# A full raw-Bass GNN layer: counting sort of edges into node blocks, a pipelined gather / matmul / scatter loop, then batch norm and layer norm

A Trainium2 kernel in raw Bass, reviewed for correctness before it was run.

## The reference

~~~python
import numpy as np
import jax
import jax.numpy as jnp
def _softmax(x, axis=-1):
    return jax.nn.softmax(x, axis=axis)
def _gelu(x):
    return jax.nn.gelu(x, approximate=True)
def _silu(x):
    return jax.nn.silu(x)
def _sigmoid(x):
    return jax.nn.sigmoid(x)
def _layernorm(x, axis=-1, eps=1e-05):
    m = jnp.mean(x, axis=axis, keepdims=True)
    v = jnp.var(x, axis=axis, keepdims=True)
    return (x - m) / jnp.sqrt(v + eps)
def _scatter_add(tgt, idx, src, axis=0):
    return tgt.at[idx].add(src)
def _segment_sum(src, seg, n):
    return jax.ops.segment_sum(src, seg, n)
kernel_name = 'mk_gnn_resnorm_d1_gnn_r8_7d9113'
def setup_inputs(seed: int=0):
    np.random.seed(seed)
    _w = jnp.asarray
    def _rec_inputs():
        import jax
        import jax.numpy as jnp
        _gk = jax.random.key(seed)
        x = -0.000202 + 1 * jax.random.normal(jax.random.fold_in(_gk, 1), (6250, 128), jnp.float32)
        src = jax.random.randint(jax.random.fold_in(_gk, 2), (100000,), 0, 6250, jnp.int32)
        dst = jax.random.randint(jax.random.fold_in(_gk, 3), (100000,), 0, 6250, jnp.int32)
        _o = jnp.argsort(dst, stable=True)
        src = src[_o]
        dst = dst[_o]
        edge_attr_10 = 0.000254407 + 0.99978 * jax.random.normal(jax.random.fold_in(_gk, 11), (100000, 10), jnp.float32)
        return (x, src, dst, edge_attr_10)
    x, src, dst, edge_attr_10 = _rec_inputs()
    def _L0_gnn_setup():
        import jax, jax.numpy as jnp
        import numpy as np
        N_NODES = 6250
        N_EDGES = 100000
        NODE_DIM = 128
        EDGE_DIM = 10
        IN_DIM = 2 * NODE_DIM + EDGE_DIM
        BN_EPS = 1e-05
        key = jax.random.key(seed)
        ks = jax.random.split(key, 8)
        h = jax.random.normal(ks[0], (N_NODES, NODE_DIM), dtype=jnp.float32)
        edge_index = jax.random.randint(ks[1], (2, N_EDGES), 0, N_NODES, dtype=jnp.int64)
        edge_feat = jax.random.normal(ks[2], (N_EDGES, EDGE_DIM), dtype=jnp.float32)
        scale = 1.0 / np.sqrt(IN_DIM)
        gate_w = jax.random.normal(ks[3], (IN_DIM, NODE_DIM), dtype=jnp.float32) * scale
        gate_b = jax.random.normal(ks[4], (NODE_DIM,), dtype=jnp.float32) * scale
        cand_w = jax.random.normal(ks[5], (IN_DIM, NODE_DIM), dtype=jnp.float32) * scale
        cand_b = jax.random.normal(ks[6], (NODE_DIM,), dtype=jnp.float32) * scale
        bn_gamma = jnp.ones((NODE_DIM,), dtype=jnp.float32)
        bn_beta = jnp.zeros((NODE_DIM,), dtype=jnp.float32)
        return {'h': h, 'edge_index': edge_index, 'edge_feat': edge_feat, 'gate_w': gate_w, 'gate_b': gate_b, 'cand_w': cand_w, 'cand_b': cand_b, 'bn_gamma': bn_gamma, 'bn_beta': bn_beta}
    _L0_gnn_all = _L0_gnn_setup()
    _L0_gnn_in = {k: v for k, v in _L0_gnn_all.items() if k in ('gate_w', 'gate_b', 'cand_w', 'cand_b', 'bn_gamma', 'bn_beta')}
    del _L0_gnn_all
    return {'x': x, 'src': src, 'dst': dst, 'edge_attr_10': edge_attr_10, 'L0_gnn_gate_w': _L0_gnn_in['gate_w'], 'L0_gnn_gate_b': _L0_gnn_in['gate_b'], 'L0_gnn_cand_w': _L0_gnn_in['cand_w'], 'L0_gnn_cand_b': _L0_gnn_in['cand_b'], 'L0_gnn_bn_gamma': _L0_gnn_in['bn_gamma'], 'L0_gnn_bn_beta': _L0_gnn_in['bn_beta']}
def reference(x, src, dst, edge_attr_10, L0_gnn_gate_w, L0_gnn_gate_b, L0_gnn_cand_w, L0_gnn_cand_b, L0_gnn_bn_gamma, L0_gnn_bn_beta):
    import jax
    import jax.numpy as jnp
    def _L0_gnn_ref(h, edge_index, edge_feat, gate_w, gate_b, cand_w, cand_b, bn_gamma, bn_beta):
        import jax, jax.numpy as jnp
        import numpy as np
        N_NODES = 6250
        N_EDGES = 100000
        NODE_DIM = 128
        EDGE_DIM = 10
        IN_DIM = 2 * NODE_DIM + EDGE_DIM
        BN_EPS = 1e-05
        src = edge_index[0]
        dst = edge_index[1]
        z = jnp.concatenate([h[src], h[dst], edge_feat], axis=1)
        g = jax.nn.sigmoid(z @ gate_w + gate_b)
        c = jax.nn.softplus(z @ cand_w + cand_b)
        m = g * c
        agg = jax.ops.segment_sum(m, src, num_segments=h.shape[0])
        mean = jnp.mean(agg, axis=0)
        var = jnp.var(agg, axis=0)
        agg_bn = (agg - mean) * jax.lax.rsqrt(var + BN_EPS) * bn_gamma + bn_beta
        return jax.nn.softplus(h + agg_bn)
    edge_index = jnp.stack([src, dst])
    x = _layernorm(x + _L0_gnn_ref(x, edge_index, edge_attr_10, L0_gnn_gate_w, L0_gnn_gate_b, L0_gnn_cand_w, L0_gnn_cand_b, L0_gnn_bn_gamma, L0_gnn_bn_beta), axis=-1)
    return x
_drawn_inputs = setup_inputs
def setup_inputs(seed=0):
    import zlib
    import numpy as np
    out = dict(_drawn_inputs(seed))
    spreads = {'L0_gnn_bn_gamma': (1.0, 0.2), 'L0_gnn_bn_beta': (0.0, 0.1)}
    factors = {'L0_gnn_gate_b': 8.0, 'L0_gnn_cand_b': 8.0}
    for name, (base, spread) in spreads.items():
        noise = np.random.default_rng([zlib.crc32(name.encode()), seed]).standard_normal(out[name].shape)
        drawn = base * np.exp(spread * noise) if base else spread * noise
        out[name] = jnp.asarray(drawn.astype(out[name].dtype))
    for name, factor in factors.items():
        out[name] = (out[name] * factor).astype(out[name].dtype)
    return out
~~~

## The kernel

A first version; none has passed the check yet.

The kernel sorts the 100000 edges by 128-node source block with a counting sort on the chip. It scatters 12-word edge records to DRAM and then processes tiles of 128 edges that all belong to one block. Node projections are computed once: the source half stays in SBUF and is expanded by one-hot matmuls, while the destination half is gathered from DRAM. Gate and candidate are formed from Exp and Ln only, messages are summed with the same one-hot, and batch norm, softplus, the residual and layer norm finish in SBUF.

~~~python
from contextlib import ExitStack
import concourse.bass as bass
from concourse import mybir
P = 128
ALU = mybir.AluOpType
ACT = mybir.ActivationFunctionType
F32 = mybir.dt.float32
BF16 = mybir.dt.bfloat16
I32 = mybir.dt.int32
U32 = mybir.dt.uint32
AX_X = mybir.AxisListType.X
BN_EPS = 1e-5
LN_EPS = 1e-5
def gnn_kernel(nc, x, src, dst, edge_attr, gate_w, gate_b, cand_w, cand_b, gamma, beta, out):
    N, D = x.shape
    E, A = edge_attr.shape
    D2 = 2 * D
    NB = -(-N // P)
    LAST = N - (NB - 1) * P
    assert D == P and NB % 2 == 1 and NB % 7 == 0
    CH = 17
    EP = -(-E // (P * 2 * CH)) * 2 * CH
    TAIL = E - (P - 1) * EP
    assert 0 < TAIL <= EP
    STAGES = EP // CH
    COLS = [(0, 6 * CH), (6 * CH, EP)]
    REC = A + 2
    LO, DST = A, A + 1
    G = 4
    RING = 4
    OHR = 8
    tiles = (E + NB * (P - 1)) // P
    GROUPS = -(-tiles // (G * OHR)) * OHR
    T = GROUPS * G
    ITERS = GROUPS // OHR
    GROWS = G * P
    SPARE = T * P
    assert EP - TAIL <= P
    GH = G.bit_length() - 1
    FILL = 8
    FROWS = T // FILL
    NCH = 7
    CB = NB // NCH
    CW = CB * D
    with ExitStack() as ctx:
        def sb(name, shape, dt=F32):
            return ctx.enter_context(nc.sbuf_tensor(name, shape, dt))
        def psum(name, shape, dt=F32):
            return ctx.enter_context(nc.psum_tensor(name, shape, dt))
        def sem(name):
            return ctx.enter_context(nc.semaphore(name))
        records = nc.dram_tensor("records", [SPARE + GROWS * P // G, REC], F32, kind="Internal").ap()
        dst_table = nc.dram_tensor("dst_table", [NB * P, D2], F32, kind="Internal").ap()
        ident = sb("ident", [P, P])
        below = sb("below", [P, P])
        upto = sb("upto", [P, P])
        ones = sb("ones", [P, P])
        node_iota = sb("node_iota", [P, P])
        tile_iota = sb("tile_iota", [NB, T])
        w_src = sb("w_src", [P, D2])
        w_dst = sb("w_dst", [P, D2])
        w_edge = sb("w_edge", [A + 1, D2])
        gamma_row = sb("gamma_row", [1, D2])
        gb = sb("gb", [P, D2])
        src_i = sb("src_i", [P, EP], I32)
        dst_i = sb("dst_i", [P, EP], I32)
        lo_i = sb("lo_i", [P, EP], I32)
        lo_f = sb("lo_f", [P, EP])
        hi_f = sb("hi_f", [P, EP], BF16)
        eq = sb("eq", [P, EP], mybir.dt.int16)
        eqb = sb("eqb", [P, EP], BF16)
        cum = sb("cum", [P, EP])
        pos = sb("pos", [P, EP])
        row_i = sb("row_i", [P, EP], I32)
        count = sb("count", [P, NB])
        first = sb("first", [P, NB])
        total_f = sb("total_f", [NB, 1])
        total_i = sb("total_i", [NB, 1], I32)
        block_tiles = sb("block_tiles", [NB, 1])
        block_end = sb("block_end", [NB, 1])
        tiles_below = sb("tiles_below", [NB, NB])
        begun = sb("begun", [NB, T])
        tile_block = sb("tile_block", [1, T], I32)
        stage = sb("stage", [P, 2, CH, REC])
        stage_row = sb("stage_row", [P, 2, CH], I32)
        fill = sb("fill", [P, FROWS, REC])
        x_in = sb("x_in", [P, 2, D])
        x_t = sb("x_t", [P, 2, D])
        src_table = sb("src_table", [P, NB * D2])
        dst_out = sb("dst_out", [P, 2, D2])
        shared = sb("shared", [P, EP * A])
        attr = shared[:, :].rearrange("p (t a) -> p t a", a=A)
        rec = sb("rec", [P, RING, G, REC])
        dst_rows = sb("dst_rows", [P, RING, G, D2])
        hot = sb("hot", [P, OHR, G * P])
        hot_t = sb("hot_t", [P, 2, G * P])
        attr_t = sb("attr_t", [A + 1, 2, G * P])
        GW = G * D2
        z = shared[:, 0:2 * GW].rearrange("p (s w) -> p s w", s=2)
        neg = shared[:, 2 * GW:4 * GW].rearrange("p (s w) -> p s w", s=2)
        parts = shared[:, 4 * GW:6 * GW].rearrange("p (s w) -> p s w", s=2)
        message = shared[:, 6 * GW:7 * GW].rearrange("p (s w) -> p s w", s=2)
        assert 7 * GW <= EP * A
        agg = sb("agg", [P, NB * D])
        xs = src_table[:, 0:NB * D]
        sq = src_table[:, NB * D:2 * NB * D]
        mean = sb("mean", [P, D])
        rstd = sb("rstd", [P, D])
        node_mean = sb("node_mean", [P, NB])
        node_rstd = sb("node_rstd", [P, NB])
        z_ps = psum("z_ps", [P, 2, GW])
        hot_ps = psum("hot_ps", [P, G * P])
        attr_ps = psum("attr_ps", [P, G * P])
        sum_ps = psum("sum_ps", [P, 2, G * D])
        S = {}
        def mk(*names):
            for n in names:
                S[n] = sem(n)
            return [S[n] for n in names]
        (src_loaded, dst_loaded, attr_loaded, weights_loaded, consts_ready, seq_done) = mk(
            "src_loaded", "dst_loaded", "attr_loaded", "weights_loaded", "consts_ready", "seq_done")
        (cleared, src_split, counted, ranked, rows_ready, base_ps, base_step) = mk(
            "cleared", "src_split", "counted", "ranked", "rows_ready", "base_ps", "base_step")
        (filled, staged, tile_blocks_ready, gb_ps, gb_ready) = mk(
            "filled", "staged", "tile_blocks_ready", "gb_ps", "gb_ready")
        scattered = [sem(f"scattered{i}") for i in range(2)]
        x_loaded = [sem(f"x_loaded{i}") for i in range(2)]
        dst_stored = [sem(f"dst_stored{i}") for i in range(2)]
        (x_turned, x_t_ready, table_ps, table_out) = mk("x_turned", "x_t_ready", "table_ps", "table_out")
        rec_loaded = [sem(f"rec_loaded{i}") for i in range(RING)]
        gathered = [sem(f"gathered{i}") for i in range(RING)]
        (hot_ready, turned, hot_t_ready, z_done, z_added, neg_ready, logs_ready, parts_ready, gate_ready,
         message_ready, summed, agg_added) = mk(
            "hot_ready", "turned", "hot_t_ready", "z_done", "z_added", "neg_ready", "logs_ready", "parts_ready",
            "gate_ready", "message_ready", "summed", "agg_added")
        (xs_loaded, col_sum, mean_ready, centered, squared, sq_sum, var_ready, std_ready, f_neg, f_log, f_y,
         f_sq, f_rstd, f_out, out_stored, nstep) = mk(
            "xs_loaded", "col_sum", "mean_ready", "centered", "squared", "sq_sum", "var_ready", "std_ready", "f_neg",
            "f_log", "f_y", "f_sq", "f_rstd", "f_out", "out_stored", "nstep")
        def after(eng, semaphore, value):
            if not isinstance(value, int) or value > 0:
                eng.wait_ge(semaphore, value)
        def steps(eng, lag, step):
            for u in range(OHR):
                step(0, u)
            with eng.Fori(1, ITERS) as it:
                for u in range(OHR):
                    step(it * OHR, u)
            for u in range(lag):
                step(GROUPS, u)
        def live(base, u, lag):
            return not isinstance(base, int) or 0 <= base + u - lag < GROUPS
        def fills(base, u, lag, inc):
            return base * (inc // RING) + ((u - lag) // RING + 1) * inc
        block = ctx.enter_context(nc.Block())
        @block.sync
        def _(sp):
            sp.wait_ge(cleared, 1)
            sp.dma_start(src_i[0:P - 1, :], src[0:(P - 1) * EP].rearrange("(p t) -> p t", t=EP)).then_inc(src_loaded, 16)
            sp.dma_start(src_i[P - 1:P, 0:TAIL], src[(P - 1) * EP:E].rearrange("(p t) -> p t", p=1)).then_inc(src_loaded, 16)
            def table_block(nb, b, rows=P):
                after(sp, x_turned, nb - 1)
                sp.dma_start(x_in[0:rows, b, :], x[bass.ds(nb * P, rows), :]).then_inc(x_loaded[b], 16)
            def table_store(nb, b):
                sp.wait_ge(table_out, nb * 2 + 2)
                sp.dma_start(dst_table[bass.ds(nb * P, P), :], dst_out[:, b, :]).then_inc(dst_stored[b], 16)
            table_block(0, 0)
            table_block(1, 1)
            sp.wait_ge(cleared, 4)
            sp.dma_start(dst_i[0:P - 1, :], dst[0:(P - 1) * EP].rearrange("(p t) -> p t", t=EP)).then_inc(dst_loaded, 16)
            sp.dma_start(dst_i[P - 1:P, 0:TAIL], dst[(P - 1) * EP:E].rearrange("(p t) -> p t", p=1)).then_inc(dst_loaded, 16)
            sp.dma_start(shared[0:P - 1, :], edge_attr[0:(P - 1) * EP, :].rearrange("(p t) a -> p (t a)", t=EP)).then_inc(attr_loaded, 16)
            sp.dma_start(shared[P - 1:P, 0:TAIL * A], edge_attr[(P - 1) * EP:E, :].rearrange("(p t) a -> p (t a)", p=1)).then_inc(attr_loaded, 16)
            with sp.Fori(0, (NB - 3) // 2) as i:
                table_block(i * 2 + 2, 0)
                table_store(i * 2, 0)
                table_block(i * 2 + 3, 1)
                table_store(i * 2 + 1, 1)
            table_block(NB - 1, 0, LAST)
            table_store(NB - 3, 0)
            table_store(NB - 2, 1)
            table_store(NB - 1, 0)
            for i in range(2):
                sp.wait_ge(scattered[i], 16 * EP // 2)
            rec_in = records[0:SPARE, :].rearrange("(g p j) c -> g p (j c)", p=P, j=G)
            def load_records(base, u):
                g, r = base + u, u % RING
                after(sp, z_added, g - RING + 1)
                sp.dma_start(rec[:, r, :, :].rearrange("p j c -> p (j c)"),
                             rec_in[bass.ds(g, 1)].rearrange("g p w -> (g p) w")).then_inc(rec_loaded[r], 16)
            steps(sp, 0, load_records)
            sp.wait_ge(z_done, GROUPS)
            sp.dma_start(xs[:, 0:(NB - 1) * D].rearrange("p (b d) -> p b d", d=D),
                         x[0:(NB - 1) * P, :].rearrange("(b p) d -> p b d", p=P)).then_inc(xs_loaded, 16)
            sp.dma_start(xs[0:LAST, (NB - 1) * D:NB * D], x[(NB - 1) * P:N, :]).then_inc(xs_loaded, 16)
            for c in range(NCH):
                sp.wait_ge(f_out, c + 1)
                b0, b1 = c * CB, min((c + 1) * CB, NB - 1)
                sp.dma_start(out[b0 * P:b1 * P, :].rearrange("(b p) d -> p b d", p=P),
                             agg[:, b0 * D:b1 * D].rearrange("p (b d) -> p b d", d=D)).then_inc(out_stored, 16)
            sp.dma_start(out[(NB - 1) * P:N, :], agg[0:LAST, (NB - 1) * D:NB * D]).then_inc(out_stored, 16)
            sp.wait_ge(out_stored, 16 * (NCH + 1))
            for b in range(2):
                sp.wait_ge(dst_stored[b], 16 * ((NB + 1 - b) // 2))
        @block.gpsimd
        def _(pool):
            pool.iota(node_iota[:, :], pattern=[[1, P]], base=0, channel_multiplier=0,
                      allow_small_or_imprecise_dtypes=True).then_inc(consts_ready, 1)
            pool.iota(tile_iota[:, :], pattern=[[1, T]], base=0, channel_multiplier=0,
                      allow_small_or_imprecise_dtypes=True).then_inc(consts_ready, 1)
            pool.iota(pos[:, :], pattern=[[1, EP]], base=SPARE - TAIL, channel_multiplier=0,
                      allow_small_or_imprecise_dtypes=True).then_inc(consts_ready, 1)
            pool.memset(ones[:, :], 1.0).then_inc(consts_ready, 1)
            pool.memset(attr_t[:, :, :], 1.0).then_inc(consts_ready, 1)
            pool.wait_ge(consts_ready, 5)
            pool.affine_select(out=ident[:, :], in_=ones[:, :], compare_op=ALU.is_equal, fill=0.0, base=0,
                               pattern=[[-1, P]], channel_multiplier=1).then_inc(consts_ready, 1)
            pool.affine_select(out=below[:, :], in_=ones[:, :], compare_op=ALU.is_gt, fill=0.0, base=0,
                               pattern=[[1, P]], channel_multiplier=-1).then_inc(consts_ready, 1)
            pool.affine_select(out=upto[:, :], in_=ones[:, :], compare_op=ALU.is_ge, fill=0.0, base=0,
                               pattern=[[1, P]], channel_multiplier=-1).then_inc(consts_ready, 1)
            pool.wait_ge(filled, 16 * FILL)
            with pool.Fori(0, STAGES // 2) as i:
                for h in range(2):
                    pool.wait_ge(staged, i * 8 + (h * 4 + 4))
                    for c in range(CH):
                        pool.indirect_dma_start(
                            out=records, out_offset=bass.IndirectOffsetOnAxis(ap=stage_row[:, h, c:c + 1], axis=0),
                            in_=stage[:, h, c, :], in_offset=None).then_inc(scattered[h], 16)
            for b in range(2):
                pool.wait_ge(dst_stored[b], 16 * ((NB + 1 - b) // 2))
            def gather(g, r, it):
                pool.wait_ge(rec_loaded[r], it)
                for j in range(G):
                    pool.indirect_dma_start(
                        out=dst_rows[:, r, j, :], out_offset=None, in_=dst_table,
                        in_offset=bass.IndirectOffsetOnAxis(ap=rec[:, r, j, DST:DST + 1].bitcast(I32), axis=0),
                    ).then_inc(gathered[r], 16)
            with pool.Fori(0, GROUPS // RING) as it:
                for r in range(RING):
                    gather(it * RING + r, r, it * 16 + 16)
        @block.scalar
        def _(act):
            for k, (w, b) in enumerate(((gate_w, gate_b), (cand_w, cand_b))):
                cols = slice(k * D, (k + 1) * D)
                act.dma_start(w_src[:, cols], w[0:D, :]).then_inc(weights_loaded, 16)
                act.dma_start(w_dst[:, cols], w[D:2 * D, :]).then_inc(weights_loaded, 16)
                act.dma_start(w_edge[0:A, cols], w[2 * D:2 * D + A, :]).then_inc(weights_loaded, 16)
                act.dma_start(w_edge[A:A + 1, cols], b.rearrange("(a d) -> a d", a=1)).then_inc(weights_loaded, 16)
            act.dma_start(gamma_row[:, 0:D], gamma.rearrange("(a d) -> a d", a=1)).then_inc(weights_loaded, 16)
            act.dma_start(gamma_row[:, D:D2], beta.rearrange("(a d) -> a d", a=1)).then_inc(weights_loaded, 16)
            act.wait_ge(cleared, 2)
            rec_fill = records[0:SPARE, :].rearrange("(i p r) c -> i p (r c)", p=P, r=FROWS)
            for i in range(FILL):
                act.dma_start(rec_fill[i], fill[:, :, :].rearrange("p r c -> p (r c)")).then_inc(filled, 16)
            def evacuate(nb, b, stored, rows=P):
                act.wait_ge(x_turned, nb + 1)
                nc.scalar.copy(x_t[:, b, 0:rows], hot_ps[:, b * P:b * P + rows]).then_inc(x_t_ready, 1)
                act.wait_ge(table_ps, nb + 1)
                nc.scalar.copy(src_table[:, bass.ds(nb * D2, D2)], z_ps[:, b, 0:D2]).then_inc(table_out, 1)
                after(act, dst_stored[b], stored)
                nc.scalar.copy(dst_out[:, b, :], z_ps[:, b, 512:512 + D2]).then_inc(table_out, 1)
            evacuate(0, 0, 0)
            evacuate(1, 1, 0)
            with act.Fori(1, (NB - 1) // 2) as i:
                evacuate(i * 2, 0, i * 16)
                evacuate(i * 2 + 1, 1, i * 16)
            evacuate(NB - 1, 0, NB // 2 * 16, LAST)
            act.wait_ge(dst_loaded, 32)
            act.wait_ge(attr_loaded, 32)
            def stage_columns(t0, h, i):
                after(act, scattered[h], i * (16 * CH))
                cols = bass.ds(t0, CH)
                nc.scalar.copy(stage[:, h, :, 0:A], attr[:, cols, :]).then_inc(staged, 1)
                nc.scalar.copy(stage[:, h, :, LO:LO + 1].rearrange("p t c -> p (t c)"), lo_f[:, cols]).then_inc(staged, 1)
                nc.scalar.copy(stage[:, h, :, DST:DST + 1].bitcast(I32).rearrange("p t c -> p (t c)"),
                               dst_i[:, cols]).then_inc(staged, 1)
                nc.scalar.copy(stage_row[:, h, :], row_i[:, cols]).then_inc(staged, 1)
            act.wait_ge(rows_ready, 1)
            first_stages = COLS[0][1] // CH
            for k in range(first_stages):
                stage_columns(k * CH, k % 2, k // 2)
            act.wait_ge(rows_ready, 2)
            with act.Fori(first_stages // 2, STAGES // 2) as i:
                for h in range(2):
                    stage_columns(i * (2 * CH) + h * CH, h, i)
            def step(base, u):
                s = base + u
                if live(base, u, 1):
                    act.wait_ge(turned, s)
                    after(act, z_done, s - 2)
                    b = (u - 1) % 2
                    nc.scalar.copy(hot_t[:, b, :], hot_ps[:, :])
                    nc.scalar.copy(attr_t[0:A, b, :], attr_ps[0:A, :]).then_inc(hot_t_ready, 1)
                if live(base, u, 3):
                    b = (u - 3) % 2
                    act.wait_ge(neg_ready, s - 2)
                    nc.scalar.activation(neg[:, b, :], neg[:, b, :], ACT.Exp).then_inc(logs_ready, 1)
                    act.wait_ge(logs_ready, s * 2 - 5)
                    nc.scalar.activation(neg[:, b, :], neg[:, b, :], ACT.Ln, bias=1.0).then_inc(logs_ready, 1)
                if live(base, u, 4):
                    b = (u - 4) % 2
                    act.wait_ge(parts_ready, s - 3)
                    gate = parts[:, b, :].rearrange("p (j d) -> p j d", d=D2)[:, :, 0:D]
                    nc.scalar.activation(gate, gate, ACT.Exp).then_inc(gate_ready, 1)
            steps(act, 4, step)
            for c in range(NCH):
                act.wait_ge(centered, c + 1)
                if c == 0:
                    act.wait_ge(col_sum, 1)
                nc.scalar.activation(sq[:, c * CW:(c + 1) * CW], agg[:, c * CW:(c + 1) * CW], ACT.Square).then_inc(squared, 1)
            act.wait_ge(var_ready, 1)
            nc.scalar.activation(rstd[:, :], rstd[:, :], ACT.Sqrt).then_inc(std_ready, 1)
            for c in range(NCH):
                part = sq[:, c * CW:(c + 1) * CW]
                act.wait_ge(f_neg, c + 1)
                nc.scalar.activation(part, part, ACT.Exp).then_inc(f_log, 1)
                act.wait_ge(f_log, 2 * c + 1)
                nc.scalar.activation(part, part, ACT.Ln, bias=1.0).then_inc(f_log, 1)
            for c in range(NCH):
                part = sq[:, c * CW:(c + 1) * CW]
                act.wait_ge(f_y, c + 1)
                nc.scalar.activation(part, agg[:, c * CW:(c + 1) * CW], ACT.Square).then_inc(f_sq, 1)
            act.wait_ge(f_rstd, 1)
            nc.scalar.activation(node_rstd[:, :], node_rstd[:, :], ACT.Sqrt).then_inc(f_rstd, 1)
        @block.vector
        def _(dve):
            v = nc.vector
            v.memset(src_i[:, :], NB * P).then_inc(cleared, 1)
            v.memset(fill[:, :, :], 0.0).then_inc(nstep, 1)
            dve.wait_ge(nstep, 1)
            v.memset(fill[:, :, LO:LO + 1], -1.0).then_inc(cleared, 1)
            v.memset(dst_i[96:P, TAIL:EP], 0).then_inc(cleared, 1)
            v.memset(shared[96:P, TAIL * A:EP * A], 0.0).then_inc(cleared, 1)
            dve.wait_ge(src_loaded, 32)
            v.tensor_scalar(lo_i[:, :], src_i[:, :], P - 1, None, ALU.bitwise_and).then_inc(src_split, 1)
            v.tensor_scalar(row_i[:, :], src_i[:, :], 7, None, ALU.logical_shift_right).then_inc(src_split, 1)
            dve.wait_ge(src_split, 2)
            v.tensor_copy(lo_f[:, :], lo_i[:, :]).then_inc(src_split, 1)
            v.tensor_copy(hi_f[:, :], row_i[:, :]).then_inc(src_split, 1)
            dve.wait_ge(src_split, 4)
            dve.wait_ge(consts_ready, 8)
            with dve.Fori(0, NB) as b:
                v.tensor_scalar(eqb[:, :], hi_f[:, :], node_iota[:, bass.ds(b, 1)], 0.0, ALU.is_equal, ALU.add,
                                accum_out=count[:, bass.ds(b, 1)]).then_inc(counted, 1)
            v.memset(agg[:, :], 0.0).then_inc(nstep, 1)
            dve.wait_ge(base_ps, 1)
            v.tensor_scalar(total_f[:, :], attr_ps[0:NB, NB:NB + 1], float(P - 1), None, ALU.add).then_inc(base_step, 1)
            dve.wait_ge(base_step, 1)
            v.tensor_copy(total_i[:, :], total_f[:, :]).then_inc(base_step, 1)
            dve.wait_ge(base_step, 2)
            v.tensor_scalar(total_i[:, :], total_i[:, :], 7, None, ALU.logical_shift_right).then_inc(base_step, 1)
            dve.wait_ge(base_step, 3)
            v.tensor_copy(block_tiles[:, :], total_i[:, :]).then_inc(base_step, 1)
            dve.wait_ge(base_step, 4)
            v.tensor_scalar(tiles_below[:, :], below[0:NB, 0:NB], block_tiles[:, 0:1], None, ALU.mult).then_inc(base_step, 1)
            dve.wait_ge(base_ps, 2)
            v.tensor_scalar(first[:, :], attr_ps[:, 256:256 + NB], float(P), -1.0, ALU.mult, ALU.add).then_inc(base_step, 1)
            v.tensor_copy(block_end[:, :], attr_ps[0:NB, 256 + NB:257 + NB]).then_inc(base_step, 1)
            dve.wait_ge(base_step, 7)
            v.tensor_tensor(first[:, :], first[:, :], attr_ps[:, 0:NB], ALU.add).then_inc(base_step, 1)
            v.tensor_scalar(begun[:, :], tile_iota[:, :], block_end[:, 0:1], None, ALU.is_ge).then_inc(base_step, 1)
            dve.wait_ge(base_step, 9)
            for n, (t0, t1) in enumerate(COLS):
                w = t1 - t0
                with dve.Fori(0, NB) as b:
                    v.tensor_scalar(eq[:, t0:t1], hi_f[:, t0:t1], node_iota[:, bass.ds(b, 1)], None,
                                    ALU.is_equal).then_inc(ranked, 1)
                    dve.wait_ge(ranked, b * 4 + (n * NB * 4 + 1))
                    v.tensor_tensor_scan(cum[:, t0:t1], eq[:, t0:t1], eq[:, t0:t1], first[:, bass.ds(b, 1)],
                                         ALU.add, ALU.bypass).then_inc(ranked, 1)
                    dve.wait_ge(ranked, b * 4 + (n * NB * 4 + 2))
                    v.copy_predicated(pos[:, t0:t1], eq[:, t0:t1], cum[:, t0:t1]).then_inc(ranked, 1)
                    v.tensor_copy(first[:, bass.ds(b, 1)], cum[:, t1 - 1:t1]).then_inc(ranked, 1)
                    dve.wait_ge(ranked, b * 4 + (n * NB * 4 + 4))
                done = n * 6
                v.tensor_copy(row_i[:, t0:t1], pos[:, t0:t1]).then_inc(nstep, 1)
                dve.wait_ge(nstep, done + 3)
                v.tensor_scalar(src_i[:, t0:t1], row_i[:, t0:t1], P - 1, GH, ALU.bitwise_and, ALU.logical_shift_left).then_inc(nstep, 1)
                v.tensor_scalar(lo_i[:, t0:t1], row_i[:, t0:t1], 7, G - 1, ALU.logical_shift_right, ALU.bitwise_and).then_inc(nstep, 1)
                v.tensor_scalar(row_i[:, t0:t1], row_i[:, t0:t1], 7 + GH, 7 + GH, ALU.logical_shift_right, ALU.logical_shift_left).then_inc(nstep, 1)
                dve.wait_ge(nstep, done + 6)
                v.tensor_tensor(row_i[:, t0:t1], row_i[:, t0:t1], src_i[:, t0:t1], ALU.bitwise_or).then_inc(nstep, 1)
                dve.wait_ge(nstep, done + 7)
                v.tensor_tensor(row_i[:, t0:t1], row_i[:, t0:t1], lo_i[:, t0:t1], ALU.bitwise_or).then_inc(nstep, 1)
                dve.wait_ge(nstep, done + 8)
                dve.sem_inc(rows_ready, 1)
                if n == 0:
                    dve.wait_ge(base_ps, 3)
                    v.tensor_scalar(tile_block[:, :].rearrange("p (k t) -> p k t", k=2), sum_ps[0:1, :, 0:T // 2], float(NB - 1), None, ALU.min).then_inc(tile_blocks_ready, 1)
                    dve.wait_ge(gb_ps, 1)
                    v.tensor_copy(gb[:, :], sum_ps[:, 0, 0:D2]).then_inc(gb_ready, 1)
            def step(base, u):
                s = base + u
                if live(base, u, 3):
                    r, b = (u - 3) % RING, (u - 3) % 2
                    dve.wait_ge(gathered[r], fills(base, u, 3, 16 * G))
                    dve.wait_ge(z_done, s - 2)
                    v.tensor_tensor(z[:, b, :], z_ps[:, b, :], dst_rows[:, r, :, :].rearrange("p j d -> p (j d)"),
                                    ALU.add).then_inc(z_added, 1)
                    dve.wait_ge(z_added, s - 2)
                    v.scalar_tensor_tensor(out=neg[:, b, :], in0=z[:, b, :], scalar=-1.0, in1=z[:, b, :], op0=ALU.mult, op1=ALU.min).then_inc(neg_ready, 1)
                if live(base, u, 0):
                    r = u % RING
                    dve.wait_ge(rec_loaded[r], fills(base, u, 0, 16))
                    after(dve, summed, s - OHR + 1)
                    v.tensor_tensor(hot[:, u, :].rearrange("p (j n) -> p j n", n=P),
                                    node_iota[:, :].unsqueeze(1).to_broadcast([P, G, P]),
                                    rec[:, r, :, LO:LO + 1].to_broadcast([P, G, P]), ALU.is_equal).then_inc(hot_ready, 1)
                if live(base, u, 4):
                    b = (u - 4) % 2
                    dve.wait_ge(logs_ready, s * 2 - 6)
                    for k, op in enumerate((ALU.min, ALU.max)):
                        def half(a):
                            return a[:, b, :].rearrange("p (j d) -> p j d", d=D2)[:, :, k * D:(k + 1) * D]
                        last = v.scalar_tensor_tensor(out=half(parts), in0=half(z), scalar=0.0, in1=half(neg), op0=op,
                                                      op1=ALU.add if k else ALU.subtract)
                    last.then_inc(parts_ready, 1)
                if live(base, u, 5):
                    b = (u - 5) % 2
                    dve.wait_ge(gate_ready, s - 4)
                    after(dve, summed, s - 6)
                    halves = parts[:, b, :].rearrange("p (j d) -> p j d", d=D2)
                    v.tensor_tensor(message[:, b, :].rearrange("p (j d) -> p j d", d=D), halves[:, :, 0:D],
                                    halves[:, :, D:D2], ALU.mult).then_inc(message_ready, 1)
                if live(base, u, 7):
                    dve.wait_ge(summed, s - 6)
                    for j in range(G):
                        at = nc.vector.value_load(tile_block[0:1, bass.ds((s - 7) * G + j, 1)], min_val=0, max_val=NB - 1)
                        after(dve, agg_added, (s - 7) * G + j)
                        part = agg[:, bass.ds(at * D, D)]
                        v.tensor_tensor(part, part, sum_ps[:, (u - 7) % 2, j * D:(j + 1) * D], ALU.add).then_inc(agg_added, 1)
            steps(dve, 7, step)
            dve.wait_ge(agg_added, T)
            base = 14
            dve.wait_ge(col_sum, 1)
            v.tensor_reduce(mean[:, :], sum_ps[:, 0, :].rearrange("p (c f) -> p f c", f=D), AX_X, ALU.add).then_inc(nstep, 1)
            dve.wait_ge(nstep, base + 1)
            v.tensor_scalar(mean[:, :], mean[:, :], 1.0 / N, None, ALU.mult).then_inc(mean_ready, 1)
            dve.wait_ge(mean_ready, 1)
            def blocks(a, c, w=CB):
                return a[:, c * CW:(c + 1) * CW].rearrange("p (b d) -> p b d", d=D)
            def every_block(a):
                return a.unsqueeze(1).to_broadcast([P, CB, D])
            for c in range(NCH):
                v.tensor_tensor(blocks(agg, c), blocks(agg, c), every_block(mean[:, :]), ALU.subtract).then_inc(centered, 1)
            dve.wait_ge(sq_sum, 1)
            v.tensor_reduce(rstd[:, :], sum_ps[:, 1, :].rearrange("p (c f) -> p f c", f=D), AX_X, ALU.add).then_inc(nstep, 1)
            dve.wait_ge(nstep, base + 2)
            v.tensor_scalar(rstd[:, :], rstd[:, :], 1.0 / N, BN_EPS, ALU.mult, ALU.add).then_inc(var_ready, 1)
            dve.wait_ge(std_ready, 1)
            v.reciprocal(rstd[:, :], rstd[:, :]).then_inc(nstep, 1)
            dve.wait_ge(nstep, base + 3)
            dve.wait_ge(gb_ready, 1)
            v.tensor_tensor(rstd[:, :], rstd[:, :], gb[:, 0:D], ALU.mult).then_inc(nstep, 1)
            dve.wait_ge(nstep, base + 4)
            dve.wait_ge(xs_loaded, 32)
            dve.wait_ge(squared, NCH)
            n = base + 4
            for c in range(NCH):
                a, xb = blocks(agg, c), blocks(xs, c)
                v.tensor_tensor(a, a, every_block(rstd[:, :]), ALU.mult).then_inc(nstep, 1)
                n += 1
                dve.wait_ge(nstep, n)
                v.tensor_tensor(a, a, every_block(gb[:, D:D2]), ALU.add).then_inc(nstep, 1)
                n += 1
                dve.wait_ge(nstep, n)
                v.tensor_tensor(a, a, xb, ALU.add).then_inc(nstep, 1)
                n += 1
                dve.wait_ge(nstep, n)
                t = agg[:, c * CW:(c + 1) * CW]
                v.scalar_tensor_tensor(out=sq[:, c * CW:(c + 1) * CW], in0=t, scalar=-1.0, in1=t, op0=ALU.mult,
                                       op1=ALU.min).then_inc(f_neg, 1)
            for c in range(NCH):
                a, xb, l = blocks(agg, c), blocks(xs, c), blocks(sq, c)
                mb = node_mean[:, c * CB:(c + 1) * CB]
                dve.wait_ge(f_log, 2 * c + 2)
                v.scalar_tensor_tensor(out=a, in0=a, scalar=0.0, in1=l, op0=ALU.max, op1=ALU.add).then_inc(nstep, 1)
                n += 1
                dve.wait_ge(nstep, n)
                v.tensor_tensor(a, a, xb, ALU.add).then_inc(nstep, 1)
                n += 1
                dve.wait_ge(nstep, n)
                v.tensor_reduce(mb, a, AX_X, ALU.add).then_inc(nstep, 1)
                n += 1
                dve.wait_ge(nstep, n)
                v.tensor_scalar(mb, mb, 1.0 / D, None, ALU.mult).then_inc(nstep, 1)
                n += 1
                dve.wait_ge(nstep, n)
                v.tensor_tensor(a, a, mb.unsqueeze(2).to_broadcast([P, CB, D]), ALU.subtract).then_inc(f_y, 1)
            for c in range(NCH):
                dve.wait_ge(f_sq, c + 1)
                v.tensor_reduce(node_rstd[:, c * CB:(c + 1) * CB], blocks(sq, c), AX_X, ALU.add).then_inc(nstep, 1)
                n += 1
            dve.wait_ge(nstep, n)
            v.tensor_scalar(node_rstd[:, :], node_rstd[:, :], 1.0 / D, LN_EPS, ALU.mult, ALU.add).then_inc(f_rstd, 1)
            dve.wait_ge(f_rstd, 2)
            v.reciprocal(node_rstd[:, :], node_rstd[:, :]).then_inc(nstep, 1)
            n += 1
            dve.wait_ge(nstep, n)
            for c in range(NCH):
                rb = node_rstd[:, c * CB:(c + 1) * CB]
                v.tensor_tensor(blocks(agg, c), blocks(agg, c), rb.unsqueeze(2).to_broadcast([P, CB, D]),
                                ALU.mult).then_inc(f_out, 1)
        @block.tensor
        def _(pe):
            def tables(nb, b, loads, rows=P):
                pe.wait_ge(x_loaded[b], loads)
                after(pe, x_t_ready, nb - 1)
                pe.transpose(hot_ps[:, b * P:b * P + rows], x_in[0:rows, b, :], ident[0:rows, 0:rows]).then_inc(x_turned, 1)
                pe.wait_ge(x_t_ready, nb + 1)
                after(pe, table_out, nb * 2 - 2)
                pe.matmul(z_ps[:, b, 0:D2], x_t[:, b, :], w_src[:, :], start=True, stop=True)
                pe.matmul(z_ps[:, b, 512:512 + D2], x_t[:, b, :], w_dst[:, :], start=True, stop=True).then_inc(table_ps, 1)
            pe.wait_ge(consts_ready, 8)
            pe.wait_ge(weights_loaded, 160)
            tables(0, 0, 16)
            tables(1, 1, 16)
            with pe.Fori(1, NB // 4) as i:
                tables(i * 2, 0, i * 16 + 16)
                tables(i * 2 + 1, 1, i * 16 + 16)
            pe.wait_ge(counted, NB)
            pe.matmul(attr_ps[:, 0:NB], below[:, :], count[:, :], start=True, stop=True)
            pe.matmul(attr_ps[0:NB, NB:NB + 1], count[:, :], ones[:, 0:1], start=True, stop=True).then_inc(base_ps, 1)
            pe.wait_ge(base_step, 5)
            pe.matmul(attr_ps[:, 256:256 + NB], ones[0:NB, :], tiles_below[:, :], start=True, stop=True)
            pe.matmul(attr_ps[0:NB, 256 + NB:257 + NB], upto[0:NB, 0:NB], block_tiles[:, :], start=True, stop=True).then_inc(base_ps, 1)
            pe.wait_ge(base_step, 9)
            for k in range(2):
                mm = pe.matmul(sum_ps[0:1, k, 0:T // 2], ones[0:NB, 0:1], begun[:, k * (T // 2):(k + 1) * (T // 2)],
                               start=True, stop=True)
            mm.then_inc(base_ps, 1)
            with pe.Fori(NB // 4, (NB - 1) // 2) as i:
                tables(i * 2, 0, i * 16 + 16)
                tables(i * 2 + 1, 1, i * 16 + 16)
            tables(NB - 1, 0, 16 * (NB // 2 + 1), LAST)
            pe.wait_ge(tile_blocks_ready, 1)
            pe.matmul(sum_ps[:, 0, 0:D2], ones[0:1, :], gamma_row[:, :], start=True, stop=True).then_inc(gb_ps, 1)
            pe.wait_ge(gb_ready, 1)
            pe.wait_ge(table_out, 2 * NB)
            def step(base, u):
                s = base + u
                if live(base, u, 1):
                    pe.wait_ge(hot_ready, s)
                    after(pe, hot_t_ready, s - 1)
                    for j in range(G):
                        pe.transpose(hot_ps[:, j * P:(j + 1) * P], hot[:, (u - 1) % OHR, j * P:(j + 1) * P], ident[:, :])
                        mm = pe.transpose(attr_ps[0:A, j * P:(j + 1) * P], rec[:, (u - 1) % RING, j, 0:A], ident[:, :])
                    mm.then_inc(turned, 1)
                if live(base, u, 2):
                    b = (u - 2) % 2
                    pe.wait_ge(hot_t_ready, s - 1)
                    after(pe, z_added, s - 3)
                    for j in range(G):
                        at = nc.tensor.value_load(tile_block[0:1, bass.ds((s - 2) * G + j, 1)], min_val=0, max_val=NB - 1)
                        to = z_ps[:, b, j * D2:(j + 1) * D2]
                        pe.matmul(to, attr_t[:, b, j * P:(j + 1) * P], w_edge[:, :], start=True, stop=False)
                        mm = pe.matmul(to, hot_t[:, b, j * P:(j + 1) * P], src_table[:, bass.ds(at * D2, D2)],
                                       start=False, stop=True)
                    mm.then_inc(z_done, 1)
                if live(base, u, 6):
                    pe.wait_ge(message_ready, s - 5)
                    after(pe, agg_added, (s - 7) * G)
                    o, b = (u - 6) % OHR, (u - 6) % 2
                    for j in range(G):
                        mm = pe.matmul(sum_ps[:, b, j * D:(j + 1) * D], hot[:, o, j * P:(j + 1) * P],
                                       message[:, b, j * D:(j + 1) * D], start=True, stop=True)
                    mm.then_inc(summed, 1)
            steps(pe, 6, step)
            def node_sums(a, to):
                full = (NB - 1) // G
                for c in range(full):
                    pe.matmul(to, ones[:, :], a[:, c * G * D:(c + 1) * G * D], start=(c == 0), stop=False)
                assert NB - 1 == full * G
                return pe.matmul(to[:, 0:D], ones[0:LAST, :], a[0:LAST, (NB - 1) * D:NB * D], start=False, stop=True)
            pe.wait_ge(agg_added, T)
            node_sums(agg, sum_ps[:, 0, :]).then_inc(col_sum, 1)
            pe.wait_ge(squared, NCH)
            node_sums(sq, sum_ps[:, 1, :]).then_inc(sq_sum, 1)
_INS = ['x', 'src', 'dst', 'edge_attr_10', 'L0_gnn_gate_w', 'L0_gnn_gate_b', 'L0_gnn_cand_w', 'L0_gnn_cand_b',
        'L0_gnn_bn_gamma', 'L0_gnn_bn_beta']
def kernel(**inputs):
    import numpy as _np
    import concourse.bacc as _bacc
    from concourse import mybir as _mybir
    from concourse.bass_utils import run_bass_kernel_spmd as _run
    nc = _bacc.Bacc("TRN2", target_bir_lowering=False, num_devices=1)
    arrays, args = {}, []
    for name in _INS:
        a = _np.ascontiguousarray(inputs[name])
        arrays[f"in_{name}_dram"] = a
        args.append(nc.dram_tensor(f"in_{name}_dram", a.shape, _mybir.dt.from_np(a.dtype), kind="ExternalInput").ap())
    shape = tuple(inputs['x'].shape)
    args.append(nc.dram_tensor("out_0_dram", shape, _mybir.dt.float32, kind="ExternalOutput").ap())
    gnn_kernel(nc, *args)
    r = _run(nc, [arrays], core_ids=[0])
    return r.results[0]["out_0_dram"]
~~~

## The check

The check is the build for the chip, then a run in the instruction-level simulator with its race detector on. The run must end, and the outputs must be finite and agree with the reference within bounds. The ways it can end:

A. it passes
B. a data race: two accesses to the same memory (SBUF, PSUM or DRAM) that nothing orders, a PSUM bank conflict among them
C. a semaphore race: a wait that different increments can meet, or an increment or clear that is not ordered with a wait and can change what the wait sees
D. deadlock or hang: instructions wait on each other for ever, whether the build finds the cycle, the simulator stops, or the run times out
E. NaN or inf turns up in an output or on the way
F. wrong values: finite, but they differ from the reference by more than the check allows
G. a read of memory that was never written or still holds another tile's data, or an access out of bounds
H. the build refuses the kernel: no space, an operand or instruction that the hardware rules do not allow, or a check of the builder such as low-precision accumulation
I. the chip stops the program with an error

## The review, before the run

**Sizes.** NB=49, LAST=106, EP=782, TAIL=686, STAGES=46, GROUPS=208, T=832, SPARE=106496. At most 829 tiles are needed. SBUF adds up to about 205,400 bytes per partition. The Trainium skill's SBUF page leaves about 208 KiB usable, so it fits. PSUM is z_ps 4 banks, hot_ps 1, attr_ps 1 and sum_ps 2, exactly eight.

**Sort.** `below` gives the exclusive prefix over partitions, and `first` is 128·tiles_before − 1 + prefix. The scan continues across the two COLS ranges through `first`. `ranked` waits use offset n·196 with four increments per trip. `nstep` is 2 before the first range, 8 after it and 14 after the second, matching `base = 14`. Pad edges have block 49, so they keep the preset position SPARE+k and land on unique rows SPARE+4k. The row formula g·512 + p·4 + j matches `"(g p j) c -> g p (j c)"`.

**Table phase.** Loads, transposes, evacuations and stores each have one transfer in flight per slot. The PE waits `table_out` 2nb−2 before reusing z_ps[b], and `x_t_ready` nb+1 keeps PE and ACT off the hot_ps bank together. The last block leaves columns 106–127 of x_t stale but written and finite.

**Staging and scatter.** `staged` reaches 8i+4h+4 at each stage. ACT reuses a slot after `scattered[h]` ≥ 272·i, the most that can have been issued by then, so partial completions cannot satisfy it. SP waits for 6256 = 23·17·16 on both. Fill DMAs precede scatters through `filled` ≥ 128.

**Main loop.**
- rec slot: SP waits `z_added` ≥ g−3. This implies group g−4 is gathered, transposed and added, so dst_rows is free too.
- hot slot: `summed` ≥ s−7 frees the slot used eight groups earlier.
- z_ps[b]: PE waits `z_added` ≥ s−3; hot_t and attr_t wait `z_done` ≥ s−2.
- sum_ps[b]: PE waits `agg_added` ≥ (s−7)·4; repeated blocks in agg are chained by the wait before each add.
- logs_ready: 2s−5 and 2s−6 equal 2g+1 and 2g+2 for their groups.
- A lag-by-lag trace finds each wait met by an earlier step or by an instruction of the same step that needs nothing from the waiting one, so no cycle.

**PSUM flags.** Several start=True groups share a bank, but each is finished before the next opens, and only bits are cleared. `node_sums` ends with a stop on 128 columns only. The skill's PSUM page says stop has no effect on hardware, so on the chip the other columns are readable.

**Uninitialised data.** Record fills give LO=−1 and DST=0, so unused rows have a zero one-hot and gather row 0. The tails of src_i, dst_i and shared are cleared before their DMAs. xs partitions 106–127 of the last block hold old src_table values; they are finite and never stored.

**Numerics.** Positions stay below 2^24 and blocks 0–49 are exact in bf16. exp(min(z,0) − log1p(exp(−|z|))) is the sigmoid. Variance is two-pass, and `ones[0:LAST]` excludes the 22 absent nodes.

**Tail.** `nstep` and `n` agree. `f_rstd` goes 1 (DVE) then 2 (ACT), in order. `out_stored` 128 equals eight DMAs.

**Doubtful places.** Same-engine read-after-write always has a wait. Some write-after-read pairs do not, such as src_i and lo_i reading row_i before its in-place shift, or z being rewritten in the prologue after parts read it. These rely on DVE order alone. The counting loop rewrites `eqb` each trip with no wait, a dead store overwritten in order. Many scatters into `records` are in flight at once; their rows are disjoint, so this is safe if the detector works from real addresses. On the build side, merging a strided size-1 dimension with `"p t c -> p (t c)"` and the int16 mask of copy_predicated are unproven.

**Least trust:** the counting loop's unguarded `eqb`, together with the concurrent scatters into `records`.

Chances: A 64%, B 12%, C 2%, D 4%, E 1%, F 5%, G 2%, H 9%, I 1%.

Forecast: A

## The result

The version failed with a data race.

~~~text
RaceCondition: Single-core race (core 0)
WRITE(eqb) without proper synchronization with prior op WRITE(eqb) which is DVE instruction #10, but this WRITE is only synchronized with DVE instructions through #9.
Prior Instruction I-895 : DVE TensorScalarPtr out=[dt.bfloat16@eqb_set:[[782, 128], [1, 782]], dt.float32@count_set:R[DVE_tmp_893][[49, 128], [1, 1]]] in=[dt.bfloat16@hi_f_set:[[782, 128], [1, 782]], dt.float32@node_iota_set:R[DVE_tmp_896][[128, 128], [1, 1]], 0] op0=AluOpType.is_equal reverse0=False op1=AluOpType.add reverse1=False apply_transpose=False is_tensor_scalar_addr=False is_scalar_tensor_tensor=False is_tensor_tensor_scan=False negate_second_output=False  update:S[counted]++1
Current Instruction I-895 : DVE TensorScalarPtr out=[dt.bfloat16@eqb_set:[[782, 128], [1, 782]], dt.float32@count_set:R[DVE_tmp_893][[49, 128], [1, 1]]] in=[dt.bfloat16@hi_f_set:[[782, 128], [1, 782]], dt.float32@node_iota_set:R[DVE_tmp_896][[128, 128], [1, 1]], 0] op0=AluOpType.is_equal reverse0=False op1=AluOpType.add reverse1=False apply_transpose=False is_tensor_scalar_addr=False is_scalar_tensor_tensor=False is_tensor_tensor_scan=False negate_second_output=False  update:S[counted]++1
~~~

## The repair

A later version passed the same check. Against the failing version:

~~~diff
--- before.py
+++ after.py
@@ -121,8 +121,8 @@
             "src_loaded", "dst_loaded", "attr_loaded", "weights_loaded", "consts_ready", "seq_done")
         (cleared, src_split, counted, ranked, rows_ready, base_ps, base_step) = mk(
             "cleared", "src_split", "counted", "ranked", "rows_ready", "base_ps", "base_step")
-        (filled, staged, tile_blocks_ready, gb_ps, gb_ready) = mk(
-            "filled", "staged", "tile_blocks_ready", "gb_ps", "gb_ready")
+        (filled, staged, taken_up, tile_blocks_ready, gb_ps, gb_ready) = mk(
+            "filled", "staged", "taken_up", "tile_blocks_ready", "gb_ps", "gb_ready")
         scattered = [sem(f"scattered{i}") for i in range(2)]
         x_loaded = [sem(f"x_loaded{i}") for i in range(2)]
         dst_stored = [sem(f"dst_stored{i}") for i in range(2)]
@@ -223,19 +223,21 @@
             with pool.Fori(0, STAGES // 2) as i:
                 for h in range(2):
                     pool.wait_ge(staged, i * 8 + (h * 4 + 4))
+                    pool.sem_inc(taken_up, 1)
                     for c in range(CH):
                         pool.indirect_dma_start(
                             out=records, out_offset=bass.IndirectOffsetOnAxis(ap=stage_row[:, h, c:c + 1], axis=0),
                             in_=stage[:, h, c, :], in_offset=None).then_inc(scattered[h], 16)
-            for b in range(2):
-                pool.wait_ge(dst_stored[b], 16 * ((NB + 1 - b) // 2))
             def gather(g, r, it):
                 pool.wait_ge(rec_loaded[r], it)
+                pool.sem_inc(taken_up, 1)
                 for j in range(G):
                     pool.indirect_dma_start(
                         out=dst_rows[:, r, j, :], out_offset=None, in_=dst_table,
                         in_offset=bass.IndirectOffsetOnAxis(ap=rec[:, r, j, DST:DST + 1].bitcast(I32), axis=0),
                     ).then_inc(gathered[r], 16)
+            for b in range(2):
+                pool.wait_ge(dst_stored[b], 16 * ((NB + 1 - b) // 2))
             with pool.Fori(0, GROUPS // RING) as it:
                 for r in range(RING):
                     gather(it * RING + r, r, it * 16 + 16)
@@ -343,6 +345,7 @@
             with dve.Fori(0, NB) as b:
                 v.tensor_scalar(eqb[:, :], hi_f[:, :], node_iota[:, bass.ds(b, 1)], 0.0, ALU.is_equal, ALU.add,
                                 accum_out=count[:, bass.ds(b, 1)]).then_inc(counted, 1)
+                dve.wait_ge(counted, b + 1)
             v.memset(agg[:, :], 0.0).then_inc(nstep, 1)
             dve.wait_ge(base_ps, 1)
             v.tensor_scalar(total_f[:, :], attr_ps[0:NB, NB:NB + 1], float(P - 1), None, ALU.add).then_inc(base_step, 1)
@@ -370,8 +373,8 @@
                     v.tensor_tensor_scan(cum[:, t0:t1], eq[:, t0:t1], eq[:, t0:t1], first[:, bass.ds(b, 1)],
                                          ALU.add, ALU.bypass).then_inc(ranked, 1)
                     dve.wait_ge(ranked, b * 4 + (n * NB * 4 + 2))
+                    v.tensor_scalar(first[:, bass.ds(b, 1)], cum[:, t1 - 1:t1], 0.0, None, ALU.add).then_inc(ranked, 1)
                     v.copy_predicated(pos[:, t0:t1], eq[:, t0:t1], cum[:, t0:t1]).then_inc(ranked, 1)
-                    v.tensor_copy(first[:, bass.ds(b, 1)], cum[:, t1 - 1:t1]).then_inc(ranked, 1)
                     dve.wait_ge(ranked, b * 4 + (n * NB * 4 + 4))
                 done = n * 6
                 v.tensor_copy(row_i[:, t0:t1], pos[:, t0:t1]).then_inc(nstep, 1)
@@ -396,6 +399,7 @@
                     r, b = (u - 3) % RING, (u - 3) % 2
                     dve.wait_ge(gathered[r], fills(base, u, 3, 16 * G))
                     dve.wait_ge(z_done, s - 2)
+                    after(dve, parts_ready, s - 4)
                     v.tensor_tensor(z[:, b, :], z_ps[:, b, :], dst_rows[:, r, :, :].rearrange("p j d -> p (j d)"),
                                     ALU.add).then_inc(z_added, 1)
                     dve.wait_ge(z_added, s - 2)
@@ -410,6 +414,7 @@
                 if live(base, u, 4):
                     b = (u - 4) % 2
                     dve.wait_ge(logs_ready, s * 2 - 6)
+                    after(dve, message_ready, s - 5)
                     for k, op in enumerate((ALU.min, ALU.max)):
                         def half(a):
                             return a[:, b, :].rearrange("p (j d) -> p j d", d=D2)[:, :, k * D:(k + 1) * D]
~~~

## Which parts matter

Each of these was run through the same check:

- the repair without its part at lines 226 to 226 (from `for c in range(CH):`) of the failing version: passed the check
- the repair without its part at lines 230 to 239 (from `for b in range(2):`) of the failing version: passed the check
- the repair without its part at lines 373 to 374 (from `v.copy_predicated(pos[:, t0:t1], eq[:, t0:t1], cum[:, t0:t1]).then_inc`) of the failing version: passed the check
- only the part of the repair at lines 346 to 346 (from `v.memset(agg[:, :], 0.0).then_inc(nstep, 1)`) of the failing version: failed with a data race ("RaceCondition: Single-core race (core 0) / WRITE(shared) without proper synchronization with prior op READ(shared) which is DVE instruction #484, but this WRITE is only synchronized with DVE instructions through #481. / Prior Instruction I-1020 : DVE TensorScalarPtr wait:S[logs_ready]>=2 out=[dt.float32@shared_set+4096:[[7820, 128], [256, 4], [1, 128]]] in=[dt.float32@shared_set:[[7820, 128], [256, 4], [1, 128]], 0, dt.float32@shared_set+2048:[[7820, 128], [256, 4], [1, 128]]] op0=AluOpType.min reverse0=False op1=AluOpType.subtract reverse1=False apply_t")
- the repair without its part at lines 399 to 413 (from `v.tensor_tensor(z[:, b, :], z_ps[:, b, :], dst_rows[:, r, :, :].rearra`) of the failing version: failed with a data race ("RaceCondition: Single-core race (core 0) / WRITE(shared) without proper synchronization with prior op READ(shared) which is DVE instruction #484, but this WRITE is only synchronized with DVE instructions through #481. / Prior Instruction I-1026 : DVE TensorScalarPtr wait:S[logs_ready]>=2 out=[dt.float32@shared_set+4096:[[7820, 128], [256, 4], [1, 128]]] in=[dt.float32@shared_set:[[7820, 128], [256, 4], [1, 128]], 0, dt.float32@shared_set+2048:[[7820, 128], [256, 4], [1, 128]]] op0=AluOpType.min reverse0=False op1=AluOpType.subtract reverse1=False apply_t")
- only the part of the repair at lines 124 to 125 (from `(filled, staged, tile_blocks_ready, gb_ps, gb_ready) = mk(`) of the failing version: failed with a data race, as before

## Why

**The fault.** The counting loop writes the whole of `eqb` on every trip and never waits for the trip before:

`v.tensor_scalar(eqb[:, :], hi_f[:, :], node_iota[:, bass.ds(b, 1)], 0.0, ALU.is_equal, ALU.add,`

It increments `counted`, but inside the loop nothing on the Vector engine waits on `counted`. The only waiter is the PE, with `pe.wait_ge(counted, NB)` after its first tables.

**The numbers.** Counting Vector instructions from 1:
- #1 to #5 are the five memsets.
- #6 and #7 are the two splits of `src_i`.
- #8 and #9 are the copies into `lo_f` and `hi_f`.
- #10 is therefore trip 0 of the counting loop.

The last own-engine wait before the loop is `dve.wait_ge(src_split, 4)`, met when #9 completes. This is the message's "only synchronized with DVE instructions through #9". Prior and current instruction are both I-895, the same line on two trips. Trip 1 is the first that can conflict with #10.

**What removes it.** The repair adds `dve.wait_ge(counted, b + 1)` at the end of the body. There is one increment per trip, so the waits run from 1 to 49 and trip b has completed before trip b+1 writes. With this part alone, the check got past `eqb` and stopped at a second race. It is real ordering, but no value depended on it: nothing reads `eqb`, and the counts go to separate columns of `count`.

**The second race, hidden behind the first.** It concerns `z`, which lies in `shared`. Continuing the count, #474 is the last instruction before `steps(dve, 7, step)`. Steps 0 to 2 issue #475 to #477, and step 3 issues #478 to #480. Step 4 issues:
- #481, the `z` add for group 1
- #482, `neg`
- #483, `hot`
- #484 and #485, the two `parts` instructions for group 0

#484 carries `S[logs_ready]>=2`, which is s·2−6 at s=4, and reads `z` slot 0. #486, in step 5, adds group 2 into slot 0 again. The last own-engine wait before it is `dve.wait_ge(z_added, s - 2)` in step 4, met by #481. Hence "through #481".

By count, only steps 5, 6 and 7 are exposed. From step 8 on, the previous step's `agg_added` waits come after its `parts` reads and cover them.

By count, `after(dve, parts_ready, s - 4)` cures this. The slot's previous user is group s−5, and `parts_ready` reaches s−4 when that group is done. Leaving out the part at lines 399 to 413 brought the same message back.

That part also holds `after(dve, message_ready, s - 5)`. By count, the `z_added` wait in the same step already covers it, or in the last step that writes `parts` the `agg_added` waits of the step before. Whether the check needs it was not run on its own.

**What has nothing to do with it.** The repair passed without each of the following, one at a time:
- The scatter's `pool.sem_inc(taken_up, 1)`. Nothing printed waits on `taken_up`.
- The part at lines 230 to 239. It moves waits past a function definition, which emits nothing, and adds another such increment.
- The change at lines 373 to 374, which moves the write of `first` ahead of `copy_predicated` and makes it a `tensor_scalar`.

Adding the `taken_up` declaration alone failed as before.

**Not settled.** Lines 346 and 399 to 413 together, with nothing else, were not run. The unchanged code also shifts `row_i` in place after two unguarded reads of it, and the check passed that. Why it objects to `z` and not to `row_i` is not shown.

## On a chip

For `eqb`, harm is unlikely: the code never reads it, and `count` is written to a different column on each trip. For `z` nothing shown decides: the Trainium skill's VectorE page warns that the drain between two Vector instructions is no data-visibility fence, but its measured failures are reads after writes, whereas here a write follows reads: #485, which also reads `z` slot 0, stands directly before #486.

## The review in hindsight

The review found both places and then talked itself out of them. It wrote: "The counting loop rewrites `eqb` each trip with no wait, a dead store overwritten in order." It also listed "z being rewritten in the prologue after parts read it", which is the second race, down to its being in the prologue. It named `eqb` under least trust, yet gave B 12% and forecast A.

The step that went wrong is "These rely on DVE order alone", treated as good enough. Two separate questions were merged: whether the value can be harmed, and whether anything orders the two accesses. Outcome B is about the second.

The code gave a strong hint before any run. The ranking loop has the same shape and rewrites `eq` and `cum` on each trip, and it closes with `dve.wait_ge(ranked, b * 4 + (n * NB * 4 + 4))`. The counting loop has an increment and no such wait. Listing the last own-engine wait before each rewrite would have given `src_split` 4, which is #9, against a write at #10.

The other half of the least-trust line, the concurrent scatters into `records`, raised no complaint, and neither did the unguarded rewrite of `row_i`. The two build doubts were unfounded: the later version passed with the same operands.

## What to carry to other kernels

In raw code checked by a race detector, do not rely on program order on one engine other than TensorE as ordering: this check refused it for `eqb` and for `z`. For each buffer rewritten in a loop, find the last completed own-engine wait before the rewrite and see whether it covers the previous access, even when the buffer is only a dump that nobody reads. In a software pipeline, count the first few trips separately: stages not yet live leave out the waits that cover the steady state. After one race is cured, look for the next, since each failing run here named one race.
